# A change to a kernel

A Trainium2 kernel in Tile for eight cores. Each change is traced through the code before it is run; then its result is given, and at the end why.

## The inputs

From the reference program:

~~~python
kernel_name = 'mk_seq_preln_d2_jaxref_r4_a160ed'
~~~

The reference program's inputs, by name, type and shape, before any split over the cores:

~~~text
L0_attn_x: bfloat16 [2, 2048, 256]
L0_attn_Wqkv: bfloat16 [768, 256]
L0_attn_Wproj: bfloat16 [256, 256]
L0_attn_bproj: bfloat16 [256]
L0_ffn_gate_w: bfloat16 [8, 256]
L0_ffn_w1: bfloat16 [8, 256, 256]
L0_ffn_w3: bfloat16 [8, 256, 256]
L0_ffn_w2: bfloat16 [8, 256, 256]
L1_attn_Wq: bfloat16 [256, 256]
L1_attn_Wk: bfloat16 [256, 256]
L1_attn_Wv: bfloat16 [256, 256]
L1_attn_Wo: bfloat16 [256, 256]
L1_ffn_centroid: bfloat16 [8, 256]
L1_ffn_Wg: bfloat16 [8, 256, 684]
L1_ffn_bg: bfloat16 [8, 684]
L1_ffn_W1: bfloat16 [8, 256, 684]
L1_ffn_b1: bfloat16 [8, 684]
L1_ffn_W2: bfloat16 [8, 684, 256]
L1_ffn_b2: bfloat16 [8, 256]
~~~

## The kernel

This version passes the check below. Parts that the changes do not touch are left out, as marked.

~~~python
import math
import ml_dtypes
import numpy as np
from concourse import mybir
BF = mybir.dt.bfloat16
F32 = mybir.dt.float32
U32 = mybir.dt.uint32
AF = mybir.ActivationFunctionType
OP = mybir.AluOpType
AX = mybir.AxisListType
ALL = [list(range(8))]
CORES = ("core_a", "core_b", "hbm")
def input_shard_spec():
    return {
        "L0_attn_x": (None, CORES, None),
        "L0_ffn_w1": (CORES, None, None),
        "L0_ffn_w3": (CORES, None, None),
        "L0_ffn_w2": (CORES, None, None),
        "L1_attn_Wq": (CORES, None),
        "L1_attn_Wk": (CORES, None),
        "L1_attn_Wv": (CORES, None),
        "L1_attn_Wo": (CORES, None),
    }
def _consts():
    r = np.arange(128)
    ident = np.eye(128)
    same = (r[:, None] // 16) == (r[None, :] // 16)
# ... lines 28 to 31 left out
    hi = np.where(lead, 0.0, 5.0)[:, None]
    xb = np.full((128, 1), 1.0 + 1e-6)
    par = (r // 16) % 2
    iota = np.tile(np.arange(8.0)[None, :], (128, 1))
    cf = np.concatenate(
        [mask8, -hi, hi, xb, (par == 0)[:, None], (par == 1)[:, None], iota,
         np.full((128, 4), -0.5), np.full((128, 4), 0.5), np.full((128, 4), math.e),
         np.eye(128)[:, :16], np.ones((128, 128)), ((r[:, None] // 16) % 4 == np.arange(4)[None, :]), lead[:, None] * -1.0, lead[:, None] * 1.0], 1)
    return cb.astype(ml_dtypes.bfloat16), cf.astype(np.float32)
def kernel(tc, ins, outs):
    nc = tc.nc
    V, S, G, T, Y = nc.vector, nc.scalar, nc.gpsimd, nc.tensor, nc.sync
# ... lines 44 to 48 left out
    with ExitStack() as es:
# ... lines 50 to 55 left out
        ET = mybir.EngineType
        es.enter_context(tc.manual_schedule(engines={ET.PE, ET.Activation, ET.DVE, ET.Pool}))
        rot = [0]
        def pm(shape, dt, name):
            rot[0] = (rot[0] + 1) % 3
            return px(shape, dt, name) if rot[0] == 2 else pg(shape, dt, name)
        def pg(shape, dt, name):
            return pp.tile(shape, dt, name=name, tag="gu", bufs=2)
        def px(shape, dt, name):
            return pp.tile(shape, dt, name=name, tag="x", bufs=1)
        def psc(shape, dt, name):
            return pp.tile(shape, dt, name=name, tag="sc", bufs=2)
        xin = l0.tile([128, 4, 256], BF, name="xin")
        Y.dma_start(out=xin[:], in_=ins["L0_attn_x"].rearrange("b (i p) d -> p (b i) d", p=128))
        cb = cp.tile([128, 264], BF, name="cb")
        S.dma_start(out=cb[:], in_=cb_d[:, :])
        rows = l0.tile([1, 256], BF, name="rows")
        S.dma_start(out=rows[:], in_=ins["L0_attn_bproj"][:].rearrange("(o d) -> o d", o=1))
        wl = l0.tile([128, 3, 2, 256], BF, name="wl")
        wqkv = l0.tile([128, 6, 256], BF, name="wqkv", tag="wqkv")
        cf = cp.tile([128, cf_np.shape[1]], F32, name="cf")
# ... lines 77 to 81 left out
        wa = l0.tile([128, 256], BF, name="wa")
        for m, nm in enumerate(("Wq", "Wk", "Wv", "Wo")):
            Y.dma_start(out=wa[32 * m:32 * m + 32, :], in_=ins["L1_attn_" + nm][:, :])
        wpr = l0.tile([128, 2, 256], BF, name="wpr")
        Y.dma_start(out=wpr[:], in_=ins["L0_attn_Wproj"].rearrange("(c p) d -> p c d", p=128))
        gc = cp.tile([16, 256], BF, name="gc")
        Y.dma_start(out=gc[0:8, :], in_=ins["L0_ffn_gate_w"][:, :])
        Y.dma_start(out=gc[8:16, :], in_=ins["L1_ffn_centroid"][:, :])
        brow = cp.tile([128, 128], BF, name="brow")
# ... lines 91 to 94 left out
        b2r = cp.tile([8, 256], BF, name="b2r")
# ... lines 96 to 106 left out
        onesb = cp.tile([1, 128], BF, name="onesb")
        V.memset(onesb[:], 1.0)
        vext = l0.tile([128, 4, 2, 129], BF, name="vext")
        V.memset(vext[:, :, :, 128:129], 1.0)
        vmes, kmes, kall, vall = [], [], [], []
        for b in range(2):
            vmes.append(cp.tile([128, 2, 16, 17], BF, name=f"vme{b}"))
            kmes.append([cp.tile([128, 256], BF, name=f"kme0{g}") for g in range(2)] if b == 0 else [cp.tile([128, 512], BF, name="kme1")])
            kall.append([cp.tile([128, 8, 256], BF, name=f"ka0{g}") for g in range(2)] if b == 0 else [cp.tile([128, 8, 512], BF, name="ka1")])
            vall.append(cp.tile([128, 8, 544], BF, name=f"va{b}"))
            V.memset(vmes[b][:, :, :, 16:17], 1.0)
        def keys(b, g):
            return kall[0][g][:] if b == 0 else kall[1][0][:].rearrange("p r (g t) -> p r g t", g=2)[:, :, g]
        wg = cp.tile([128, 2, 43 * 128], BF, name="wg")
        wu = cp.tile([128, 2, 43 * 128], BF, name="wu")
        def load_gu():
            for c in range(2):
                for w, nm in ((wg, "L1_ffn_Wg"), (wu, "L1_ffn_W1")):
                    for h in range(2):
                        Y.dma_start(out=w[:, c, h * 2736:(h + 1) * 2736].rearrange("p (e h) -> p e h", e=4),
                                    in_=ins[nm][4 * h:4 * h + 4, c * 128:(c + 1) * 128, :].rearrange("e p h -> p e h"))
# ... lines 128 to 130 left out
        x1 = cp.tile([128, 4, 256], F32, name="x1")
        x2 = cp.tile([128, 4, 256], F32, name="x2")
        neglead, lead1 = cf[:, 181:182], cf[:, 182:183]
        EPS = 1e-6
        def ln(src, n, tag):
            st = sp.tile([128, n, 6], F32, name="st", tag="st" + tag)
            mv = sp.tile([128, n, 2], F32, name="mv", tag="mv" + tag)
            for t in range(n):
                V.bn_stats(st[:, t], src(t))
            for t in range(n):
                V.bn_aggr(mv[:, t], st[:, t])
            rs = sp.tile([128, n], F32, name="rs", tag="rs" + tag)
            ve = sp.tile([128, n], F32, name="ve", tag="ve" + tag)
            V.tensor_scalar(ve[:], mv[:, :, 1], 1e-5, None, op0=OP.add)
            G.tensor_tensor(rs[:], ve[:], eneg[:, :n], op=OP.pow)
            return mv, rs
        def pw(src, n, tag):
            o = sp.tile([128, n], F32, name="pw", tag="pw" + tag)
            G.tensor_tensor(o[:], src, epos[:, :n], op=OP.pow)
            return o
        def top2(lg, tag):
            m8 = sp.tile([128, 8], F32, name="m8", tag="m8" + tag)
            i8 = sp.tile([128, 8], U32, name="i8", tag="i8" + tag)
            f8 = sp.tile([128, 2], F32, name="f8", tag="f8" + tag)
            V.max(m8[:], lg)
            V.max_index(i8[:], m8[:], lg)
            V.tensor_copy(f8[:], i8[:, 0:2])
            return m8, f8
        def weights(dst, f8, th, half):
            w01 = sp.tile([128, 2], F32, name="w01", tag="w01")
            V.tensor_scalar(w01[:, 0:1], th[:], 0.5 * half, 0.5 * half, op0=OP.mult, op1=OP.add)
            V.tensor_scalar(w01[:, 1:2], th[:], -0.5 * half, 0.5 * half, op0=OP.mult, op1=OP.add)
            t1 = sp.tile([128, 8], F32, name="t1", tag="t1")
            t2 = sp.tile([128, 8], F32, name="t2", tag="t2")
            V.tensor_scalar(t1[:], iota8, f8[:, 0:1], w01[:, 0:1], op0=OP.is_equal, op1=OP.mult)
            V.tensor_scalar(t2[:], iota8, f8[:, 1:2], w01[:, 1:2], op0=OP.is_equal, op1=OP.mult)
            V.tensor_add(dst, t1[:], t2[:])
        def bcast(dst, src):
            with tc.collective(replica_groups=ALL, shared_outs=[dst[:]], sems=1) as cc:
                (r0,) = cc.sems
                n = cc.remote_dma_broadcast_einops(dst[:], src, remote_sem=r0, repeat="R p f -> S p R f")
                cc.wait_inc(r0, n, acquire=[dst[:]])
        wqkvT = l0.tile([128, 2, 768], BF, name="wqkvT")
        xnTs = [l0.tile([128, 2, 256], BF, name=f"xnT{b}") for b in range(2)]
        wmA = l0.tile([128, 1024], BF, name="wmA")
        wmB = l0.tile([128, 768], BF, name="wmB")
        wallA = cp.tile([128, 8, 1024], BF, name="wallA", tag="wallA")
        wallB = cp.tile([128, 8, 768], BF, name="wallB", tag="wallB")
# ... lines 179 to 186 left out
        xn = l0.tile([128, 4, 256], BF, name="xn")
# ... lines 188 to 206 left out
        phk = l0.tile([128, 4, 256], BF, name="phk")
        kvss = [l0.tile([128, 2, 17], F32, name=f"kvs{b}") for b in range(2)]
        kvas = [l0.tile([128, 8, 34], F32, name=f"kva{b}") for b in range(2)]
# ... lines 210 to 218 left out
        def q_mm(b):
            qp = (psc if b else pm)([128, 2, 256], F32, "qp")
            qps.append(qp)
            for g in range(2):
                for c in range(2):
                    T.matmul(qp[:, g], wqkvT[:, c, g * 128:(g + 1) * 128], xnTs[b][:, c], start=(c == 0), stop=(c == 1))
        def key_exp(b):
            ek = l0.tile([128, 2, 256], BF, name="ek", bufs=2)
            S.activation(ek[:], kvps[b][:, :, 0:256], AF.Exp)
            S.copy(vext[:, 2 * b:2 * b + 2, :, 0:128], kvps[b][:, :, 256:512].rearrange("p i (g m) -> p i g m", g=2))
            return ek
        def key_min(ek):
            V.tensor_scalar(ek[:], ek[:], 1.0, None, op0=OP.min)
        def key_phi(b, ek):
            V.scalar_tensor_tensor(phk[:, 2 * b:2 * b + 2], kvps[b][:, :, 0:256], 0.0, ek[:], op0=OP.max, op1=OP.add)
        def sums_mm(b):
            kp = pm([128, 2, 129], F32, "kp")
            for g in range(2):
                for i in range(2):
                    T.matmul(kp[:, g], phk[:, 2 * b + i, g * 128:(g + 1) * 128], vext[:, 2 * b + i, g], start=(i == 0), stop=(i == 1))
            return kp
        def sums(b, kp):
            km = l0.tile([128, 2, 8, 16], BF, name="km", bufs=2)
            V.tensor_mul(km[:], kp[:, :, 0:128].rearrange("p g (h m) -> p g h m", h=8), mask8.unsqueeze(1).unsqueeze(3).to_broadcast([128, 2, 8, 16]))
            V.tensor_reduce(kvss[b][:, :, 0:16], km[:].rearrange("p g h m -> p g m h"), axis=AX.X, op=OP.add)
            V.tensor_copy(kvss[b][:, :, 16:17], kp[:, :, 128:129])
            bcast(kvas[b], kvss[b][:].rearrange("p a b -> p (a b)"))
        def q_exp(b):
            eq = l0.tile([128, 2, 256], BF, name="eq", tag=f"eq{b}")
            S.activation(eq[:], qps[b][:], AF.Exp)
            return eq
        def q_phi(b, eq):
            qT = l0.tile([128, 2, 256], BF, name=f"qT{b}")
            qTs.append(qT)
            V.tensor_scalar(eq[:], eq[:], 1.0, None, op0=OP.min)
            V.scalar_tensor_tensor(qT[:], qps[b][:], 0.0, eq[:], op0=OP.max, op1=OP.add)
        def kv_recv(b):
            kvr = l0.tile([128, 2, 17], F32, name="kvr", bufs=2)
            V.tensor_reduce(kvr[:].rearrange("p a b -> p (a b)"), kvas[b][:].rearrange("p r f -> p f r"), axis=AX.X, op=OP.add)
            kvbd = l0.tile([128, 2, 8, 17], BF, name="kvbd", bufs=2)
            V.tensor_mul(kvbd[:], kvr[:].unsqueeze(2).to_broadcast([128, 2, 8, 17]),
                         mask8.unsqueeze(1).unsqueeze(3).to_broadcast([128, 2, 8, 17]))
            kvbds.append(kvbd)
# ... lines 262 to 276 left out
        bbs = l0.tile([128, 256], BF, name="bbs")
# ... lines 278 to 290 left out
        wprT = l0.tile([128, 2, 256], BF, name="wprT")
# ... lines 292 to 296 left out
        gcT = cp.tile([128, 2, 16], BF, name="gcT")
# ... lines 298 to 301 left out
        def out0(b):
# ... lines 303 to 309 left out
            den = sp.tile([128, 2, 16], F32, name="den")
            V.tensor_scalar(den[:], o17[:, :, :, 16], 1e-6, None, op0=OP.add)
            V.reciprocal(den[:], den[:])
            oa = l0.tile([128, 2, 16, 16], BF, name="oa", bufs=2)
# ... lines 314 to 320 left out
            oT = l0.tile([128, 2, 2, 128], BF, name="oT", bufs=2)
# ... lines 322 to 329 left out
        we0 = cp.tile([128, 4, 8], F32, name="we0")
        x2Ts = {"late": False}
        def moe0_head(b):
# ... lines 333 to 335 left out
            for i in range(2):
                xm = wp.tile([128, 256], BF, name="xm", bufs=2)
# ... lines 338 to 340 left out
            x2T = wp.tile([128, 2, 256], BF, name="x2T", bufs=2)
# ... lines 342 to 348 left out
        def moe0_route(b):
# ... lines 350 to 356 left out
            m8 = sp.tile([128, 2, 8], F32, name="rm8")
            i8 = sp.tile([128, 2, 8], U32, name="ri8")
            f8 = sp.tile([128, 2, 2], F32, name="rf8")
            dif = sp.tile([128, 2], F32, name="rdif")
# ... lines 361 to 367 left out
            th = sp.tile([128, 2], F32, name="rth")
            S.activation(th[:], dif[:], AF.Tanh, scale=0.5)
            yield
            w = sp.tile([128, 2, 2], F32, name="rw")
            V.tensor_scalar(w[:, 0], th[:], 0.5 * half, 0.5 * half, op0=OP.mult, op1=OP.add)
            V.tensor_scalar(w[:, 1], th[:], -0.5 * half, 0.5 * half, op0=OP.mult, op1=OP.add)
            tk = sp.tile([128, 2, 2, 8], F32, name="rtk")
# ... lines 375 to 379 left out
        def moe0_gu(b, e, defer=False):
# ... lines 381 to 386 left out
            sg = l0.tile([128, 2, 256], BF, name="sg", bufs=2)
            S.activation(sg[:], gu[:, 0], AF.Silu)
            def product():
                hh = wp.tile([128, 2, 256], BF, name="hh", bufs=3)
                V.tensor_mul(hh[:], sg[:], gu[:, 1])
                return hh
            return product if defer else product()
        def moe0_dn(b, e, hh, alloc):
            dp = alloc([128, 2, 256], F32, "dp")
# ... lines 396 to 398 left out
            if alloc is not px and (b == 1 or e < 6):
                ys = l0.tile([128, 2, 256], BF, name="ys", bufs=2)
# ... lines 401 to 407 left out
        EARLY = 3
        lk = {"x": None, "g": None}
        def moe0_late(b):
            x2T = x2Ts[b]
            def dn(e, hh):
                lk["x"] = "A"
                dp = px([128, 2, 256], F32, "dp")
                for i in range(2):
                    for f in range(2):
                        T.matmul(dp[:, i], hh[:, f, i * 128:(i + 1) * 128], wallB[:, e, f * 256:(f + 1) * 256], start=(f == 0), stop=(f == 1))
                    yield 262
                lk["x"] = None
                for i in range(2):
                    t = 2 * b + i
                    V.scalar_tensor_tensor(x1[:, t], dp[:, i], we0[:, t, e:e + 1], x1[:, t], op0=OP.mult, op1=OP.add)
            prev = None
            for e in range(EARLY, 8):
                gu = []
                lk["g"] = "A"
                for k in range(2):
                    gp = pg([128, 2, 256], F32, "g0")
                    for f in range(2):
                        for c in range(2):
                            T.matmul(gp[:, f], wallA[:, e, k * 512 + c * 256 + f * 128:k * 512 + c * 256 + f * 128 + 128], x2T[:, c], start=(c == 0), stop=(c == 1))
                        if f == 0:
                            if k == 1:
                                th = wp.tile([128, 2, 256], BF, name="th0", bufs=2)
# ... lines 435 to 437 left out
                    if k == 1:
                        ga = wp.tile([128, 2, 256], BF, name="ga0", bufs=2)
                        V.scalar_tensor_tensor(ga[:], th[:], 1.0, gu[0][:], op0=OP.add, op1=OP.mult)
                        hh = wp.tile([128, 2, 256], BF, name="hh", bufs=3)
# ... lines 442 to 452 left out
        waT = cp.tile([128, 2, 4, 256], BF, name="waT")
        qpad = cp.tile([128, 2, 2, 4, 256], BF, name="qpad")
        qss = []
        qwait = [False]
        def prep(b):
            st = sp.tile([128, 2, 6], F32, name="pst")
            mv = sp.tile([128, 2, 2], F32, name="pmv")
# ... lines 460 to 463 left out
            rs = sp.tile([128, 2], F32, name="prs")
# ... lines 465 to 468 left out
            spt = wp.tile([128, 2, 256], F32, name="spt", bufs=1)
            ss = sp.tile([128, 2], F32, name="ss")
            sqj = wp.tile([128, 256], BF, name="sqj", bufs=1)
            for i in range(2):
                V.tensor_scalar(spt[:, i], x1[:, 2 * b + i], mv[:, i, 0:1], rs[:, i:i + 1], op0=OP.subtract, op1=OP.mult)
                V.tensor_scalar(spt[:, i], spt[:, i], -8.0, 8.0, op0=OP.max, op1=OP.min)
                if b == 0:
                    S.activation(sqj[:, 1:256], spt[:, i, 1:256], AF.Square, accum_out=ss[:, i:i + 1])
                else:
                    V.scalar_tensor_tensor(sqj[:, 1:256], spt[:, i, 1:256], 1.0, spt[:, i, 1:256], op0=OP.mult, op1=OP.mult, accum_out=ss[:, i:i + 1])
            yield
            rt3 = sp.tile([128, 3, 2], F32, name="rt3")
# ... lines 481 to 488 left out
            z = sp.tile([128, 2], F32, name="z")
            w_ = sp.tile([128, 2], F32, name="w_")
            V.tensor_scalar(z[:], rt3[:, 0], 1.0 + EPS, None, op0=OP.max)
            V.tensor_add(w_[:], z[:], rt3[:, 1])
            lnw = sp.tile([128, 2], F32, name="lnw")
            d0 = sp.tile([128, 2], F32, name="d0")
            dn = sp.tile([128, 2], F32, name="dn")
# ... lines 496 to 502 left out
            fv = sp.tile([128, 2], F32, name="fv")
            V.scalar_tensor_tensor(fv[:], lnw[:], 0.001, dn[:], op0=OP.max, op1=OP.mult)
            vb = wp.tile([128, 2, 256], BF, name="vb")
# ... lines 506 to 509 left out
            vT = wp.tile([128, 2, 256], BF, name="vT")
# ... lines 511 to 516 left out
            def projmm(which):
                pr = pm([128, 2, 256], F32, "pr")
                for g in range(2):
                    for c in range(2):
                        T.matmul(pr[:, g], waT[:, c, which, g * 128:(g + 1) * 128], vT[:, c], start=(c == 0), stop=(c == 1))
                return pr
            def proj(which, pr=None):
                cl = wp.tile([128, 2, 256], BF, name="cl", bufs=2)
                pr = pr or projmm(which)
                V.tensor_scalar(cl[:], pr[:], lo5, hi5, op0=OP.max, op1=OP.min)
                sq = wp.tile([128, 2, 256], BF, name="sq", bufs=2)
                V.tensor_mul(sq[:], cl[:], cl[:])
                return cl, sq
            def vproj():
                vp = pm([128, 2, 256], F32, "vp")
                for i in range(2):
                    for c in range(2):
                        T.matmul(vp[:, i], vT[:, c, i * 128:(i + 1) * 128], waT[:, c, 2], start=(c == 0), stop=(c == 1))
                return vp
            def vfin(vp, cpy):
                cpy(vmes[b][:, :, :, 0:16], vp[:].rearrange("p i (h m) -> p i h m", h=16))
                bcast(vall[b], vmes[b][:].rearrange("p a b c -> p (a b c)"))
            qs = wp.tile([128, 2, 256], BF, name="qs", bufs=2)
            qss.append(qs)
            if b == 0:
                def mm(dst, which, g):
                    for c in range(2):
                        T.matmul(dst, waT[:, c, which, g * 128:(g + 1) * 128], vT[:, c], start=(c == 0), stop=(c == 1))
                def clip(pr, shape, tags):
                    cl = wp.tile(shape, BF, name="clh", tag=tags[0], bufs=2)
                    V.tensor_scalar(cl[:], pr[:], lo5, hi5, op0=OP.max, op1=OP.min)
                    sq = wp.tile(shape, BF, name="sqh", tag=tags[1], bufs=2)
                    return cl, sq
                def lead(sq, shape, alloc, tag):
                    sm = alloc(shape, F32, "sm")
                    T.matmul(sm[:], bsum, sq[:], start=True, stop=True)
                    x0 = wp.tile(shape, BF, name="x0h", tag=tag, bufs=2)
                    S.activation(x0[:], sm[:], AF.Sqrt, bias=xb1)
                    return x0
                def kfin(g, x0, cl):
                    V.scalar_tensor_tensor(kmes[0][g][:], x0, neglead, cl, op0=OP.mult, op1=OP.add)
                    bcast(kall[0][g], kmes[0][g][:])
                def qfin(g, x0, cl):
                    V.scalar_tensor_tensor(qs[:, g], x0, lead1, cl, op0=OP.mult, op1=OP.add)
                    for p_ in range(4):
                        V.tensor_scalar(qpad[:, 0, g, p_], qs[:, g], par[p_], None, op0=OP.mult)
# ... lines 563 to 584 left out
            xe = wp.tile([128, 2, 2, 8, 16], BF, name="xe", bufs=1)
            V.memset(xe[:], 0.0)
            def roots(sq, sign):
# ... lines 588 to 593 left out
                sr = sp.tile([128, 32], F32, name="sr")
# ... lines 595 to 633 left out
        def drain(it):
            for _ in it:
                pass
        def chain(*its):
            for it in its:
                yield from it
        bcol = cp.tile([128, 2, 43], BF, name="bcol")
        bcolf = cp.tile([128, 2, 43], F32, name="bcolf")
        csqb = cp.tile([128, 8], F32, name="csqb")
        def late_consts():
# ... lines 644 to 652 left out
            csq = sp.tile([16, 1], F32, name="csq")
            cj = wp.tile([16, 256], BF, name="cj")
            V.scalar_tensor_tensor(cj[:], gc[:], 1.0, gc[:], op0=OP.mult, op1=OP.mult, accum_out=csq[:])
            cdg = sp.tile([16, 16], F32, name="cdg")
# ... lines 657 to 665 left out
        def idle(n):
            for _ in range(n):
                yield
        def wat_copies():
            wat = wallB[:, :, 512:768].rearrange("p r (c m e) -> p c m r e", c=2, m=4)
            for c in range(2):
                for m in range(4):
                    G.tensor_copy(waT[:, c, m].rearrange("p (r e) -> p r e", r=8), wat[:, c, m])
                yield
        o0, o1, h0 = out0(0), out0(1), moe0_head(0)
        h1 = moe0_head(1)
        kv_recv(0)
        next(o0)
        next(o0)
        q_phi(1, eq1)
        kv_recv(1)
        for it in (o0, o0, o1, h0, o1, h0, h0):
            next(it)
        drain(wat_copies())
        r0 = moe0_route(0)
# ... lines 686 to 688 left out
        for e in range(1, 8):
# ... lines 690 to 692 left out
            if e < 7:
                next(side, None)
        moe0_dn(0, 7, hp, pm)
        p0 = prep(0)
        f_, h_ = [], []
        for k, _ in enumerate(p0):
            if k == 0:
                next(side, None)
                next(side, None)
            if k == 4:
                drain(side)
# ... lines 704 to 707 left out
            if k in (8, 9):
                for e in ((0, 1) if k == 8 else (2,)):
                    moe0_dn(1, e, h_[e], psc if e == 2 else pm)
        e0.close()
        wqs = ExitStack()
        wq = wqs.enter_context(tc.sbuf_pool(name="work1", bufs=2, reuse_waits="tile"))
        wds = {}
        def load_wd():
            for h, es_ in enumerate(((0, 1, 3, 4), (2, 5, 6, 7))):
                n = sum(span[e][1] - span[e][0] + 1 for e in es_)
                wd = cp.tile([128, n, 256], BF, name=f"wd{h}", tag=("wallB", "wallA")[h])
# ... lines 719 to 742 left out
        def gate_gu():
            V.memset(wg[:, :, 5472:5504], 0.0)
            V.memset(wu[:, :, 5472:5504], 0.0)
            for w in (wg, wu):
                for c in range(2):
                    for h in range(2):
                        V.tensor_copy(w[0:1, c, h * 2736:h * 2736 + 1], vall[0][0:1, 0, 0:1])
            load_gu()
        cond = []
        def flag():
            mx = sp.tile([128, 5], F32, name="mx")
# ... lines 754 to 759 left out
            m2 = sp.tile([128, 2], F32, name="m2")
            V.tensor_reduce(m2[:, 0:1], mx[:, 0:3], axis=AX.X, op=OP.min)
            V.tensor_reduce(m2[:, 1:2], mx[:, 3:5], axis=AX.X, op=OP.max)
            fl = cp.tile([128, 8, 2], F32, name="fl")
# ... lines 764 to 766 left out
            fm = sp.tile([128, 2], BF, name="fm")
# ... lines 768 to 774 left out
            f2_ = sp.tile([1, 2], F32, name="f2_")
# ... lines 776 to 779 left out
            bad = cp.tile([1, 1], mybir.dt.int32, name="bad")
# ... lines 781 to 787 left out
        def emit_scores(s):
            blk, g, r, c = steps[s]
            b, i = blk // 2, blk % 2
            kk = keys(b, g)
            sc = psc([128, 2, 4, 128], F32, "scr")
            for j in range(2):
                T.matmul(sc[:, j], kk[64 * j:64 * j + 64, r, c * 128:(c + 1) * 128],
                         qpad[64 * j:64 * j + 64, b, g, :, i * 128:(i + 1) * 128], start=True, stop=True)
            scs[s] = sc
        def emit_exp(s):
            pt = wq.tile([128, 2, 4, 128], BF, name="pt", bufs=3 + 2)
            S.activation(pt[:].rearrange("p a b c -> p (a b c)"), scs.pop(s)[:].rearrange("p a b c -> p (a b c)"), AF.Exp, scale=0.25)
            pts[s] = pt
        def emit_av(s):
# ... lines 802 to 804 left out
            if first:
                avs[blk] = pp.tile([128, 16, 17], F32, name="av", tag="av", bufs=1)
# ... lines 807 to 814 left out
            if last:
                rec = sp.tile([128, 16], F32, name="rec")
                V.reciprocal(rec[:], av[:, :, 16])
                o_sb = wq.tile([128, 16, 16], BF, name="o_sb")
# ... lines 819 to 821 left out
        def pro(t, gap=1, last=False):
# ... lines 823 to 828 left out
            oT = wq.tile([128, 2, 128], BF, name="oT2", bufs=1)
# ... lines 830 to 835 left out
            o2s = wq.tile([128, 256], F32, name="o2s", bufs=1)
            V.tensor_copy(o2s[:], o2[:])
            junk = wq.tile([128, 256], F32, name="junk", bufs=1)
            n2 = sp.tile([128, 1], F32, name="n2")
# ... lines 840 to 842 left out
            ex = sp.tile([128, 1], F32, name="ex")
# ... lines 844 to 846 left out
            ri = sp.tile([128, 2], F32, name="ri")
# ... lines 848 to 851 left out
            sh = sp.tile([128, 1], F32, name="sh")
# ... lines 853 to 855 left out
            s2 = sp.tile([128, 1], F32, name="s2")
# ... lines 857 to 866 left out
            xm = wq.tile([128, 256], BF, name="xm2", bufs=1)
# ... lines 868 to 874 left out
            x3T = wq.tile([128, 2, 128], BF, name="x3T")
            V.tensor_copy(x3T[:], tp[:])
            x3h = x3T
            if not last:
                x3h = wq.tile([128, 2, 128], BF, name="x3h")
                V.tensor_scalar(x3h[:], tp[:], 0.5, None, op0=OP.mult)
            we = sp.tile([128, 8], F32, name="we1")
            info[t] = (x3h, x3T, we, 1.0 if last else 2.0)
            yield
            lp = px([128, 8], F32, "lp2")
# ... lines 885 to 887 left out
            xf = wq.tile([128, 256], F32, name="xf2", bufs=1)
            V.tensor_scalar(xf[:], x2[:, t], mv[:, 0, 0:1], rs[:, 0:1], op0=OP.subtract, op1=OP.mult)
            xsq = sp.tile([128, 1], F32, name="xsq")
            V.scalar_tensor_tensor(junk[:], xf[:], 1.0, xf[:], op0=OP.mult, op1=OP.mult, accum_out=xsq[:])
            d2 = sp.tile([128, 8], F32, name="d2")
# ... lines 893 to 898 left out
            dif = sp.tile([128, 1], F32, name="dif2")
            V.tensor_sub(dif[:], ds[:, 0:1], ds[:, 1:2])
            yield
            th = sp.tile([128, 1], F32, name="th")
# ... lines 903 to 905 left out
            web = sp.tile([128, 8], BF, name="web")
# ... lines 907 to 911 left out
            weT = sp.tile([8, 128], BF, name="weT")
# ... lines 913 to 919 left out
        def chunks(q):
            return range(4 * q, min(4 * q + 4, 43))
        def gmm(dst, w, q, xT, ks=(0, 1, 2, 3)):
            for k, j in enumerate(chunks(q)):
                if k not in ks:
                    continue
                for c in range(2):
                    T.matmul(dst[:, k], w[:, c, 128 * j:128 * j + 128], xT[:, c], start=(c == 0), stop=(c == 1))
        def pav(shape, dt, name):
            return pp.tile(shape, dt, name=name, tag="av", bufs=1)
        def down_mm(e, st, alloc):
            return [dp for _, dp in down_part(e, st, alloc)][-1]
        def down_part(e, st, alloc):
            dp = alloc([128, 256], F32, "dp1")
            wd, base = wds[e]
            j0, j1 = span[e]
            for j in range(j0, j1 + 1):
                T.matmul(dp[:], st[j // 4][:, j % 4], wd[:, base + j - j0], start=(j == j0), stop=(j == j1))
                if j == j0 + 2:
                    yield 393, dp
            yield 131 * (j1 - j0 - 2), dp
        def down_add(t, e, dp):
            we = info[t][2]
            if e == 7:
                yms[t] = wq.tile([128, 256], BF, name="ym")
            V.scalar_tensor_tensor(yms[t][:] if e == 7 else x2[:, t], dp[:], we[:, e:e + 1], x2[:, t], op0=OP.mult, op1=OP.add)
        yms = {}
        def store(t):
            ym = yms[t]
            ya = wq.tile([128, 8, 256], BF, name="ya", bufs=1)
            bcast(ya, ym[:])
            ob = out[t // 2].rearrange("(r i p) d -> i p r d", r=8, i=2)
            Y.dma_start(out=ob[t % 2], in_=ya[:])
        f2 = "p a b -> p (a b)"
        use_act = [False]
        def moe1(t):
            x3h, x3T, we, _ = info[t]
            raw, st = {}, {}
            def gate(q, mul):
                gb, th, ub = raw.pop(q)
                n = len(chunks(q))
                ga = wq.tile([128, 4, 128], BF, name="ga1")
                V.scalar_tensor_tensor(ga[:, :n].rearrange(f2), th[:, :n].rearrange(f2), 1.0, gb[:, :n].rearrange(f2), op0=OP.add, op1=OP.mult)
                hh = wq.tile([128, 4, 128], BF, name="hh1", bufs=6)
                mul(hh[:, :n], ga[:, :n], ub[:, :n])
                st[q] = hh
            for h in range(2 * last_q + 7):
                q = h // 2
                if q <= last_q:
                    n, j = len(chunks(q)), 4 * q
                if h % 2 == 0 and q - 1 in raw:
                    th = wq.tile([128, 4, 128], BF, name="th1")
                    m = len(chunks(q - 1))
                    S.activation(th[:, :m], raw[q - 1][0][:, :m], AF.Tanh)
                    raw[q - 1][1] = th
                if h % 2 == 0:
                    if use_act[0] and q <= last_q:
                        yield from moe1_tail(t, q, st, lambda: [gate(k, V.tensor_mul) for k in list(raw)], True)
                        return
                    if q <= last_q:
                        while lk["g"] is not None:
                            yield
                        lk["g"] = "M"
                        gp = pg([128, 4, 128], F32, "gp1")
                        gmm(gp, wg, q, x3h, (0, 1))
                        yield 264
                        gmm(gp, wg, q, x3h, (2, 3))
                        gb = wq.tile([128, 4, 128], BF, name="gb1")
                        lk["g"] = None
                        V.tensor_add(gb[:, :n], gp[:, :n], bcol[:, 0, j:j + n].unsqueeze(2).to_broadcast([128, n, 128]))
                        yield 132 * (n - 2)
                elif q <= last_q:
                    while lk["g"] is not None:
                        yield
                    lk["g"] = "M"
                    up = pg([128, 4, 128], F32, "up1")
                    gmm(up, wu, q, x3T, (0, 1))
                    yield 264
                    gmm(up, wu, q, x3T, (2, 3))
                    ub = wq.tile([128, 4, 128], BF, name="ub1")
                    lk["g"] = None
                    V.tensor_add(ub[:, :n], up[:, :n], bcol[:, 1, j:j + n].unsqueeze(2).to_broadcast([128, n, 128]))
                    raw[q] = [gb, None, ub]
                    yield 132 * (n - 2)
                if h % 2 and 1 <= q <= last_q + 1:
                    gate(q - 1, G.tensor_mul)
                for e in range(8):
                    if 2 * need[e] + 6 == h:
                        while lk["x"] is not None:
                            yield
                        lk["x"] = "M"
                        for c, dp in down_part(e, st, px):
                            yield c
                        down_add(t, e, dp)
                        lk["x"] = None
                yield
            store(t)
            yield
        rot3 = [0]
        swap = [False]
        entered = [False]
        full = [0]
        held, adds, keeps = [], [], [1]
        def flush(keep=0):
            while adds:
                down_add(*adds.pop(0))
            while len(held) > keep:
                st, p_, u_, sgs, tag = held.pop(0)
                if not isinstance(sgs, list):
                    n = len(chunks(p_))
                    hh = wq.tile([128, 4, 128], BF, name="hh4", tag=tag[0], bufs=tag[1])
                    V.tensor_mul(hh[:, :n], sgs[:, :n], u_[:, :n])
                    st[p_] = hh
                    continue
                hh = wq.tile([128, 4, 128], BF, name="hh2", tag=tag[0], bufs=tag[1])
                for k, j in enumerate(chunks(p_)):
                    V.scalar_tensor_tensor(hh[:, k], u_[:, k], bcolf[:, 1, j:j + 1], sgs[k][:], op0=OP.add, op1=OP.mult)
                st[p_] = hh
        def moe1_tail(t, q0=0, st=None, before=None, rest_of=False):
            x3h, x3T, we, gs = info[t]
            entered[0] = True
            st = {} if st is None else st
            todo = [e for e in range(8) if 2 * need[e] + 6 >= 2 * q0]
            for q in range(q0, last_q + (4 if rest_of else 3)):
                nxt = None
                if q == q0 + 1 and before:
                    before()
                if q <= last_q:
                    rot3[0] += 1
                    if rot3[0] % 3 == 0:
                        g_, u_ = pg([128, 4, 128], F32, "gt1")[:], pg([128, 4, 128], F32, "ut1")[:]
                    else:
                        gu = psc([128, 2, 4, 128], F32, "gu1")
                        g_, u_ = gu[:, 0], gu[:, 1]
                    gmm(g_, wg, q, x3h)
                    gmm(u_, wu, q, x3T)
                    flush(keeps[0])
                    if (rest_of and (not full[0] & 2 or full[0] & 4 and q % 2 == 0)) or (not rest_of and (q == last_q or q % 2 and q < last_q - 1)):
                        sg = wq.tile([128, 4, 128], BF, name="sg4", tag="th1")
                        ub = wq.tile([128, 4, 128], BF, name="ub4", tag="ub1")
                        for k, j in enumerate(chunks(q)):
                            S.activation(sg[:, k], g_[:, k], AF.Silu, bias=bcolf[:, 0, j:j + 1], scale=gs)
                        for k, j in enumerate(chunks(q)):
                            S.activation(ub[:, k], u_[:, k], AF.Identity, bias=bcolf[:, 1, j:j + 1])
                        nxt = (st, q, ub, sg, ("hh1", 6) if rest_of else ("hh2", 6))
                    sgs = []
                    for k, j in enumerate(chunks(q) if nxt is None else ()):
                        sg = wq.tile([128, 128], BF, name="sg1", tag=("th1", "gb1", "ub1", "ga1")[k])
                        S.activation(sg[:], g_[:, k], AF.Silu, bias=bcolf[:, 0, j:j + 1], scale=gs)
                        sgs.append(sg)
                    nxt = nxt or (st, q, u_, sgs, ("hh1", 6) if rest_of else ("hh2", 6))
                flush(0 if nxt is None or not rest_of else keeps[0])
                if nxt:
                    held.append(nxt)
                while not full[0] & 1 and todo and need[todo[0]] + (3 if rest_of else 2) <= q:
                    while len(adds) > (1 if full[0] & 4 else 0):
                        down_add(*adds.pop(0))
                    e = todo.pop(0)
                    swap[0] = not swap[0]
                    adds.append((t, e, down_mm(e, st, px if swap[0] and full[0] & 4 else pav)))
                yield
            flush()
            store(t)
            yield
        N = len(steps)
        sideA = chain(moe0_late(1), prep(1), flag())
        sideB = chain(load_wd(), late_consts())
        pros, moes = [], []
        ended = set()
        def step_(key, it):
            try:
                return next(it)
            except StopIteration:
                ended.add(key)
        def free(me, banks="xg"):
            return all(lk[k] in (None, me) for k in banks)
        def advance(key, it, credit, must=""):
            while credit > 0 or any(lk[k] == key for k in must):
                c = step_(key, it)
                if c is None:
                    break
                credit -= c
            return credit
        def all_moes():
            for t in range(3):
                while t not in info:
                    yield
                yield
                yield from moe1(t)
        rest = all_moes()
        ca = cm = 0
        emit_scores(0)
        for s in range(N):
            if s + 1 < N:
                emit_scores(s + 1)
            emit_exp(s)
            if lk["x"] == "P":
                lk["x"] = None
            if s == 4:
                gate_gu()
            if s >= 2 and not (qwait[0] and s < 48):
                if free("A"):
                    ca = advance("A", sideA, min(ca, 0) + 650)
            if s >= 20 and x2Ts["late"] and free("B"):
                step_("B", sideB)
            if s >= 32 and s % 32 == 3 + 1:
                t = s // 32 - 1
                pros.append((t, pro(t)))
            for t, p in pros:
                if t not in ended and free("P", "x"):
                    step_(t, p)
            if s % (8 if s < 64 else 4):
                advance("M", rest, 1e9)
            if s >= 3:
                emit_av(s - 3)
        for s in range(N - 3, N):
            emit_av(s)
        use_act[0] = True
        lk["x"] = None
        full[0] = 3
        while not entered[0]:
            next(rest)
        p = pro(3, 0, True)
        next(p)
        npro = 1
        full[0] = 0
        while 3 not in info:
            next(p)
            npro += 1
            if npro <= 6:
                full[0] = 3 if npro >= 4 else 0
                keeps[0] = 0 if npro == 2 else 1
                next(rest, None)
        full[0] = 6
        keeps[0] = 1
        flush()
        next(p)
        pace = [3, 1, 1, 0, 1]
        for q, _ in enumerate(moe1_tail(3)):
            if q < 5:
                next(rest, None)
            for _ in range(pace[q] if q < 5 else 1):
                step_(3, p)
            next(rest, None)
        drain(p)
        drain(rest)
        drain(sideA)
        wqs.close()
        def exact(t):
            b, i = t // 2, t % 2
            mx = wq.tile([128, 16, 4], F32, name="mxs")
            mq = wq.tile([128, 16], BF, name="mq")
            for h in range(16):
                g, j, p_ = h // 8, h % 8 // 4, h % 4
                for u in range(4):
                    sm = psc([128, 2, 256], F32, "smx")
                    T.matmul(sm[:], qpad[64 * j:64 * j + 64, b, g, p_, i * 128:(i + 1) * 128], keys(b, g)[64 * j:64 * j + 64, 2 * u:2 * u + 2, :], start=True, stop=True)
                    V.tensor_reduce(mx[:, h, u:u + 1], sm[:].rearrange("p a b -> p (a b)"), axis=AX.X, op=OP.max)
            V.tensor_reduce(mq[:], mx[:], axis=AX.X, op=OP.max)
            tp = px([16, 128], BF, "tpmq")
            T.transpose(tp[:], mq[:], ident)
            nm = wq.tile([16, 16, 128], BF, name="nm")
            V.tensor_mul(nm[:], tp[:].unsqueeze(1).to_broadcast([16, 16, 128]), id16.unsqueeze(2).to_broadcast([16, 16, 128]))
            mb = wq.tile([128, 16, 128], BF, name="mb")
            for u in range(4):
                mp = pg([128, 4, 128], F32, "mp")
                T.matmul(mp[:], on16[:], nm[:, 4 * u:4 * u + 4], start=True, stop=True)
                V.tensor_copy(mb[:, 4 * u:4 * u + 4], mp[:])
            for s in range(32 * t, 32 * t + 32):
                emit_scores(s)
                sc, g = scs[s], steps[s][1]
                V.tensor_sub(sc[:].rearrange("p j q t -> p (j q) t"), sc[:].rearrange("p j q t -> p (j q) t"), mb[:, 8 * g:8 * g + 8])
                emit_exp(s)
                emit_av(s)
            drain(pro(t, 1, True))
            drain(moe1_tail(t))
        with tc.If(cond[0] != 0):
            with tc.sbuf_pool(name="work2", bufs=1) as wq:
                on16 = wq.tile([16, 128], BF, name="on16")
                V.memset(on16[:], 1.0)
                info.clear()
                for t in range(4):
                    exact(t)
~~~

## The check

Each version is built for the chip and then run in the instruction-level simulator with its race detector on. The run must end, and the outputs must be finite and agree with the reference within bounds. A version can fail by a data race, a semaphore race, a deadlock, NaN or inf, wrong values, a read of memory that it has not written, or a refusal by the build. The simulator fills memory that was never written with NaN and refuses most reads of bytes that still belong to an earlier tile. Tile gives a tile its slot at its first write; tiles of one tag take their slots in the order in which the code first writes them, while other ready work may be reordered; a deadlock over slots is found when the kernel is built.

## Change 1, to the kernel above

~~~diff
--- before.py
+++ after.py
@@ -1143,12 +1143,12 @@
         next(p)
         npro = 1
         full[0] = 0
+        next(rest)
         while 3 not in info:
             next(p)
             npro += 1
             if npro <= 6:
                 full[0] = 3 if npro >= 4 else 0
-                keeps[0] = 0 if npro == 2 else 1
                 next(rest, None)
         full[0] = 6
         keeps[0] = 1
~~~

### Trace

1. The diff has two hunks, both in the code after the score loop.
 - `next(rest)` is added after `full[0] = 0` and before `while 3 not in info:`. It emits one more `moe1_tail(..., rest_of=True)` trip: PSUM tags "sc"/"gu", SBUF tags "th1", "ub1", "hh1", and possibly a down product in tag "av".
 - `keeps[0] = 0 if npro == 2 else 1` is removed. `keeps` starts as `[1]`, so `flush` always keeps one held entry in the loop.

2. Where does `rest` stand? `while not entered[0]: next(rest)` ends at the first yield of `moe1_tail`, so trip q0 has run with `full[0] = 3`. Its gate tiles are a list, its `u_` is in PSUM, and `held` is [q0].

3. Does the added trip q0+1 overfill PSUM with `keeps` at 1? `rot3` cycles sc, sc, the two gu slots: three places. Trip q0+1 leaves held = [q0, q0+1]. Trip q0+2 writes the third place, then `flush(1)` reads q0 before q0+3 reuses its place. That closes.

4. Do the ACT tags overfill? At q0+1 `before()` reads the raw "th1", "gb1" and "ub1" tiles first. `sg4` and `ub4` take those freed slots beside q0's list. At q0+2 the flush of q0 precedes the next `sg4`. With `bufs=2` inherited from the pool, this closes too.

5. Which trips have down products? `full[0] & 1` blocks them. Before the change: q0+1 and q0+2 run with full 0, then npro 4, 5, 6 give q0+3 to q0+5 with full 3. After: q0+1 to q0+3 with full 0, and q0+4 to q0+6 with full 3, if the loop reaches npro 6. Then `full[0] = 6` and `flush()` with keep 0 writes every held hidden tile, so `hh` of trip q0+6 is written there.

6. What is q0? Stages of `pro` are partly left out, so it is estimated. `advance("M", ...)` moves about one `h` per call. A whole `moe1` needs 2*10+7 = 27 trips plus a store. From about s = 46, two tokens blocks fill most of the 128 steps, so t = 2 is entered near its beginning. The closing loop agrees: for five trips it calls `next(rest)` twice, 10 calls, which covers q = 6 to 13 and the store if q0 = 0 and the loop emitted 1 to 5.

7. Count "hh1" with q0 = 0. The tag has 6 buffers: `("hh1", 6)`. Trips 0 to 5 fill them, after block 1's tiles were consumed. Trip 6 needs the slot of hh[0]. Taking 43 chunks over 8 experts of 684 rows, expert 0 covers chunks 0 to 5, so need[0] = 1, and its product reads hh[0] and hh[1]. In a rest trip it is emitted when `need[todo[0]] + 3 <= q`, so q >= 4.

8. Old order: trips 1 and 2 are too early, 3 to 5 are blocked, the `flush()` ends with hh[5], which fits. Trip 6 with full 6 emits expert 0 before hh[6] is flushed. New order: trips 1, 2, 3 are too early, 4, 5, 6 are blocked, and the `flush()` writes hh[6] on VectorE while expert 0's product has not been emitted.

9. Could the product still run from the TensorE queue while VectorE waits? After `flush()` the code emits `next(p)`, whose `lp = px([128, 8], F32, "lp2")` takes the single "x" slot. Its reading line is left out; the printed distance and weight work that follows is on VectorE, behind the blocked hh[6]. Then come `moe1_tail(3)` trip 0 and rest trip 7, whose matmuls take places already flushed.

10. Rest trip 7 reaches expert 0: `swap[0]` goes False to True and `full[0] & 4` holds, so `down_mm` uses `px`. Its first write waits for the lp tile to be released. If lp's reader is on VectorE, it sits behind hh[6], and hh[6] waits for this product: a cycle. The schedule is manual for these engines, and the Trainium skill states that VectorE is strict FIFO, so the reader cannot pass hh[6].

11. Other q0 values: for q0 = 1 to 5 the old order would meet the same hh1 shortage if npro reached 6, which supports q0 = 0 or a late entry. For q0 = 6 the added trip would be harmless.

12. Each trip, product and add is still emitted once. No fresh unread memory appears. The foremost fault is the hh1 slot cycle, resting on q0 near 0, at least six `pro` stages before `info[3]`, and lp's unseen reader. Forecast: the build finds a deadlock over slots.

Verdict before the run: it deadlocks (chance of passing: 25 in 100).

### Result

The version deadlocked.

~~~text
concourse.bass_interp.DeadlockException: Deadlock detected!
Tile hh2_4167 (needed by I-4168, InstTensorScalarPtr from kernel.py::1036) is waiting for a slot of tag 'hh1' of pool 'work1' (bufs=6); all of that tag's slots are held by hh2_4002, hh2_4143, hh2_4162, hh4_4037, hh4_4077, hh4_4114.
Tile dp1_4241 (needed by I-4242, InstMatmult from kernel.py::937) is waiting for a slot of tag 'x' of pool 'ps' (bufs=1); all of that tag's slots are held by lp2_4172.
Tile sg1_4233 (needed by I-4234, InstActivation from kernel.py::1068) is waiting for a slot of tag 'th1' of pool 'work1' (bufs=2); all of that tag's slots are held by sg1_4148, sg1_4207.
If the tiles on a line above must be live at the same time, raise bufs= for their tag or give some of them another tag.
Core 0, ins I-4169, InstTensorScalarPtr from kernel.py::1036 deadlocked waiting for instruction I-4168, InstTensorScalarPtr from kernel.py::1036 to start in instruction I-4169
Core 0, ins I-4170, InstTensorScalarPtr from kernel.py::1036 deadlocked waiting for instruction I-4168, InstTensorScalarPtr from kernel.py::1036 to start in instruction I-4170
Core 0, ins I-4176, InstTensorScalarPtr from kernel.py::889 deadlocked waiting for instruction I-4171, InstTensorScalarPtr from kernel.py::1036 to start in instruction I-4176
Core 0, ins I-4178, InstTensorScalarPtr from kernel.py::891 deadlocked waiting for instruction I-4176, InstTensorScalarPtr from kernel.py::889 to complete in instruction I-4178
Core 0, ins I-4180, InstTensorScalarPtr from kernel.py::893 deadlocked waiting for instruction I-4178, InstTensorScalarPtr from kernel.py::891 to start in instruction I-4180
Core 0, ins I-4181
~~~

## Trying a fix

Steps 7, 8 and 10 found this fault: the six listed 'hh1' tiles are trips q0 to q0+5, hh2_4167 is q0+6, and dp1_4241, whose product would free a slot, waits on lp2_4172. The added `next(rest)` needs one loop trip fewer, so the final flush ends at q0+5.

~~~diff
--- before.py
+++ after.py
@@ -1148,5 +1148,5 @@
             next(p)
             npro += 1
-            if npro <= 6:
+            if npro <= 5:
                 full[0] = 3 if npro >= 4 else 0
                 next(rest, None)
~~~

One trip before the loop and four inside leave exactly six hidden tiles at `flush()`, the 'hh1' count. Trip q0+6 then emits expert 0's product before its own hidden tile is written. With one entry kept, each flush precedes reuse of its PSUM place and 'th1' or 'ub1' slot. PSUM rotation afterwards matches the passing version. The remaining risk is the left-out `pro` code around the earlier trip. Chance of passing: 90 in 100.

The patched version passed the check.

The run confirms that the patched version passes the check; it was not run on a chip. The patch cures the fault. It keeps the early trip and the constant `keeps[0]`, but gives up the sixth trip before `flush()`, so one trip moves forward and none is gained there. The forecast's expert 0 product in trip q0+6 assumes entry at q = 0 and `need[0]` = 1, inferred from left-out lines.

## Why change 1 failed

A hidden tile keeps its slot until the products that read it have run, so the VectorE write that needs the slot deadlocks when the product that frees it waits, directly or over another slot, for work queued on VectorE behind that write. Here the product's own tile dp1_4241 waits for the "x" slot of lp2_4172, and the message shows the VectorE work of `pro` at lines 889 to 893 waiting behind the blocked write; the line that reads lp is left out. The rule comes from the code and the message. Before the change, the entry trip and five loop trips made six tiles by the final `flush()`, exactly the six buffers.

On a chip. The build stops while the instructions are being ordered, so no program exists and nothing reaches a chip.

The trace in hindsight. The forecast was right and reached the real cause. Step 8 decided it, with "4, 5, 6 are blocked" and hh[6] written before expert 0's product; step 10 closed the cycle through `px`.

Step 1 is false in "two hunks": the diff has one hunk with two edits. Step 4 is false for the entry the trace settled on: "`before()` reads the raw" tiles. At q = 0 nothing has been put in `raw`, so it reads none.

Step 6 guessed the entry point ("From about s = 46"). Steps 9 and 10 rested on lp's unseen reader, and step 7 on an inferred `need`. The failing result settles that npro reached 6, since two hh2 tiles follow the three hh4 ones before the blocked hh2_4167, and that lp2_4172 holds "x". The entry at q = 0 is likely from the count of tail tiles and from step 11; the names of the 'hh1' tiles alone would also fit an entry at q = 1, where expert 0's product comes in trip 4 and frees the only tile named `hh1`. The pass of the patched version, with its last flushed tile at q0+5, agrees with the slot count.

To carry over. When a change adds a producer trip ahead of a flush, count the live tiles of the output tag against its `bufs`, and check that the consumer that frees the oldest can run without waiting for anything queued behind the write that needs its slot. Emitting it before that write, with nothing of its own that waits for the write, is the simple way; if it is emitted later, also check its engine's queue and the slot of its own output.
